# A change to a kernel

A Trainium2 kernel in raw Bass. Each change is traced through the code before it is run; then its result is given, and at the end why.

## The inputs

The reference program's inputs, by name, type and shape:

~~~text
x: float32 [32, 128, 512]
ctx_2048: float32 [32, 128, 512]
mask_Bx1xSxS2_ff0: float32 [32, 1, 128, 128]
L0_xattn_Wq: float32 [512, 512]
L0_xattn_bq: float32 [512]
L0_xattn_Wk: float32 [512, 128]
L0_xattn_bk: float32 [128]
L0_xattn_Wv: float32 [512, 128]
L0_xattn_bv: float32 [128]
L0_xattn_Wo: float32 [512, 512]
L0_xattn_bo: float32 [512]
L0_xattn_gamma: float32 [512]
L0_xattn_beta: float32 [512]
L1_xattn_ln1_w: float32 [512]
L1_xattn_ln1_b: float32 [512]
L1_xattn_ln2_w: float32 [512]
L1_xattn_ln2_b: float32 [512]
L1_xattn_maa_x: float32 [512]
L1_xattn_maa_w1: float32 [512, 160]
L1_xattn_maa_w2: float32 [5, 32, 512]
L1_xattn_maa_stack: float32 [5, 512]
L1_xattn_time_decay: float32 [512]
L1_xattn_decay_w1: float32 [512, 64]
L1_xattn_decay_w2: float32 [64, 512]
L1_xattn_faaaa: float32 [32, 16]
L1_xattn_Wr: float32 [512, 512]
L1_xattn_Wk: float32 [512, 512]
L1_xattn_Wv: float32 [512, 512]
L1_xattn_Wg: float32 [512, 512]
L1_xattn_Wo: float32 [512, 512]
L1_xattn_gn_w: float32 [512]
L1_xattn_gn_b: float32 [512]
L1_xattn_ffn_maa_k: float32 [512]
L1_xattn_ffn_maa_r: float32 [512]
L1_xattn_ffn_Wk: float32 [512, 512]
L1_xattn_ffn_Wr: float32 [512, 512]
L1_xattn_ffn_Wv: float32 [512, 512]
~~~

## The kernel

This version passes the check below. Parts that the changes do not touch are left out, as marked.

~~~python
from contextlib import ExitStack
import concourse.bass as bass
from concourse import mybir
P = 128
B, L, E = 32, 128, 512
NC = E // P
NB = 2
G = B // NB
T = NB * L
KVH, NH, HD = 8, 32, 16
GRP = NH // KVH
HC = P // HD
MAA, DEC = 32, 64
EPS0, EPS = 1e-6, 1e-5
# ... lines 15 to 20 stand in the diff
for _n, _w in (("bq", 4), ("bk", 1), ("ln1_w", 4), ("ln1_b", 4), ("ln2_w", 4), ("ln2_b", 4), ("maa_x", 4),
               ("maa", 20), ("td", 4), ("u", 4), ("gn_w", 4), ("gn_b", 4), ("mk", 4), ("mr", 4)):
    COLS[_n] = (sum(w for _, w in COLS.values()), _w)
NCOL = sum(w for _, w in COLS.values())
MIX = [1, 3, 0, 2, 4]
UNIT_D = [0, 4, 1, 5, 2, 6, 3, 7]
UNITS = NC * len(UNIT_D)
SLOTS = 6
SCORES = NB * 2 * NC
class Signal:
    def __init__(self, sem, per, by=1):
        self.sem, self.per, self.by = sem, per, by
    def after(self, g, n):
        return (g * self.per + n) * self.by
# ... lines 35 to 37 left out
        for key, bank in jobs:
# ... lines 39 to 41 left out
    def of(self, key):
        return self.place[key][0]
    def earlier(self, key, g):
        k, n = self.place[key]
        return g * self.uses[k] + n
    def through(self, key, g):
        return self.earlier(key, g) + 1
def due(value):
    return not isinstance(value, int) or value > 0
def ring(jobs, banks):
    return [(key, banks[n % len(banks)]) for n, key in enumerate(jobs)]
def attention_slots():
    slots = {}
# ... lines 55 to 63 stand in the diff
        if n % 4 == 3:
            k = n // 4
            at(s + 4, "values", k)
            if k % 2:
                at(s + 4, "gather", k // 2)
                at(s + 5, "project", k // 2)
                for name, after in (("norm0", 6), ("apply0", 7), ("affine0", 7), ("norm1", 9), ("apply1", 10)):
                    at(s + after, name, k // 2)
    s += 11
    at(s, "turn_n", 0), at(s, "turn_n", 1), at(s + 1, "shift", 0), at(s + 3, "low", 0)
# ... lines 74 to 80 stand in the diff
            ("B", "proj", 2), ("D", "turn_m", 0), ("D", "turn_m", 1), ("D", "shift2", 0), ("B", "mix", 4),
            ("B", "proj", 3), ("D", "ffn_k", 0), ("D", "ffn_k", 1), ("D", "ffn_r", 0), ("D", "ffn_r", 1),
            ("D", "ffn_v", 0), ("D", "ffn_v", 1), ("B", "keep", 0), ("B", "proj", 4)]
NO_PRODUCT = ("norm", "values", "gather", "norm0", "apply0", "affine0", "norm1", "apply1", "shift")
def x_jobs():
    a = [(s[0], s[1]) for slot in A_SLOTS for s in slot if s[0] not in NO_PRODUCT]
    b = []
    for sec, name, n in DB_STEPS:
        if sec == "B" and name == "mix":
            b += [("mix", 2 * n), ("mix", 2 * n + 1)]
        if sec == "B" and name == "proj":
            b += [("tdecay", 0)] if n == 0 else []
            b += [("proj", 2 * n), ("proj", 2 * n + 1)]
    return ring(a + b, [0, 1, 2, 4])
def y_jobs():
    c = [(("state_v", u), 5 + u % 2) for u in range(UNITS)] + [(("readout", h), 7) for h in range(NC)]
    d = [(name, n) for sec, name, n in DB_STEPS if sec == "D" and name not in ("groupnorm", "norm2", "apply2", "shift2")]
    return c + ring(d, [5, 6, 7])
def build(nc, x, ctx, mask, w, out):
    XB, YB = Banks(x_jobs()), Banks(y_jobs())
    ctxs = ExitStack()
    with ctxs:
        def sb(name, shape):
            return ctxs.enter_context(nc.sbuf_tensor(name, [P] + list(shape), F32))
        def sem(name):
            return ctxs.enter_context(nc.semaphore(name))
        wq, wk, wv, wo = sb("wq", [NC, E]), sb("wk", [NC, P]), sb("wv", [NC, P]), sb("wo", [NC, E])
        w1, w2s, dw1 = sb("w1", [NC, 5 * MAA]), sb("w2s", [E]), sb("dw1", [NC, DEC])
        low2 = sb("low2", [E])
        big = {n: sb(n, [NC, E]) for n in ("wr", "wkk", "wvv", "wg", "wo2", "fk", "fr", "fv")}
        rows = sb("rows", [3 * E + P])
        bo_r, gam_r, bet_r, bv_r = (rows[:, 0:E], rows[:, E:2 * E], rows[:, 2 * E:3 * E], rows[:, 3 * E:])
        cols = sb("cols", [NCOL])
# ... lines 114 to 120 stand in the diff
        bqn, bkm = sb("bqn", [NC]), sb("bkm", [2])
        def col(name, c):
            o = COLS[name][0] + c
            return cols[:, o:o + 1]
        xin, keep = sb("xin", [NB, E]), sb("keep", [NB, E])
        cin, nmask, s0 = sb("cin", [NB, E]), sb("nmask", [NB, L]), sb("s0", [NC, NB, HD])
        kbd, vpad = sb("kbd", [NB, KVH, L]), sb("vpad", [NB, KVH, 32])
        prev, prev2 = sb("prev", [NC, NB, 2]), sb("prev2", [NC, NB])
# ... lines 129 to 136 stand in the diff
        vs = sb("vs", [T])
        U = sb("shared", [8464])
        at = [0]
        def view(n, pattern=None, **k):
            ap = U[:, at[0]:at[0] + n]
            at[0] += n
            assert at[0] <= 8464
            return ap.rearrange(pattern, **k) if pattern else ap
        xT = view(NC * T, "p (c b t) -> p c b t", c=NC, b=NB)
        cT = view(NC * T, "p (c b t) -> p c b t", c=NC, b=NB)
        qT = view(NC * T, "p (c b t) -> p c b t", c=NC, b=NB)
        pr = view(4 * 4 * L, "p (s j t) -> p s j t", s=4, j=4)
        pT = view(4 * NC * L, "p (j c t) -> p j c t", j=4, c=NC)
        oT = view(NB * NC * L, "p (b c t) -> p b c t", b=NB, c=NC)
        at[0] = 0
        lnb = view(NB * E, "p (b e) -> p b e", b=NB)
        xnT = view(NC * NB * (L + 1), "p (c b t) -> p c b t", c=NC, b=NB)
# ... lines 154 to 156 left out
        mnT = view(NC * NB * (L + 1), "p (c b t) -> p c b t", c=NC, b=NB)
# ... lines 158 to 160 left out
        e1 = lnb.rearrange("p b e -> p (b e)").rearrange("p (c b t) -> p c b t", c=NC, b=NB)
        gth = e1
        kk = mnT.rearrange("p c b t -> p (c b t)")[:, 0:NC * T].rearrange("p (c b t) -> p c b t", c=NC, b=NB)
        stf = st.ap().rearrange("p s n -> p (s n)") if hasattr(st, "ap") else st[:].rearrange("p s n -> p (s n)")
        sq = stf[:, 0:NC * T].rearrange("p (c n) -> p c n", c=NC)
        ln2 = stf[:, 0:NB * E].rearrange("p (b e) -> p b e", b=NB)
        sx2 = stf[:, NC * T:2 * NC * T].rearrange("p (c b t) -> p c b t", c=NC, b=NB)
        bank = [ctxs.enter_context(nc.psum_tensor(f"bank{n}", [P, 512], F32)) for n in range(8)]
        filled = [sem(f"bank{n}_filled") for n in range(8)]
        emptied = [sem(f"bank{n}_emptied") for n in range(8)]
        loaded_w = [sem(f"loaded_w{n}") for n in range(4)]
# ... lines 172 to 188 left out
        rows2 = Signal(sem("prev_row_before_ln2"), 1)
        st_n = [Signal(sem(f"ln{n}_stats"), NB) for n in range(3)]
        ag_n = [Signal(sem(f"ln{n}_aggr"), NB) for n in range(3)]
        rs_n = [Signal(sem(f"ln{n}_var_eps"), NB) for n in range(3)]
        pw_n = [Signal(sem(f"ln{n}_rstd"), NB) for n in range(3)]
        ap_n = [Signal(sem(f"ln{n}_applied"), NB) for n in range(3)]
        gammad = Signal(sem("gamma_done"), NB)
        betad = Signal(sem("beta_done"), NB)
        shifted = Signal(sem("shifted"), 1)
# ... lines 198 to 203 stand in the diff
        first = Signal(sem("first_state"), UNITS)
        outer = Signal(sem("outer_done"), UNITS)
        scanned = Signal(sem("scan_done"), UNITS)
        weighed = Signal(sem("state_times_r"), UNITS)
        summed = Signal(sem("state_summed"), UNITS // 2)
        rk_done = Signal(sem("r_times_k"), NC)
        diag = Signal(sem("diag_done"), NC)
        squared = Signal(sem("squared"), 2)
        newton = Signal(sem("newton"), 11)
# ... lines 213 to 231 left out
        block = ctxs.enter_context(nc.Block())
        @block.sync
        def _(sp):
# ... lines 235 to 248 left out
            def load_s(g):
                if due(first.after(g, 0)):
                    sp.wait_ge(first.sem, first.after(g, 0))
                src = sg[g][:, 2 * E:2 * E + HD * E].rearrange("b (c p d) -> p c b d", c=NC, p=P)
# ... lines 253 to 258 left out
            def wload(n, dst, src):
                sp.dma_start(dst, src).then_inc(loaded_w[n], 16)
            load_c(0)
            wload(0, consts[:], w["consts"])
            wload(0, cols[:], w["columns"])
            wload(0, rows[:], w["rows"].to_broadcast([P, 3 * E + P]))
            sp.dma_start(xin[:], xg[0]).then_inc(loaded_x.sem, 16)
            for dst, n in ((wk, "wk"), (wv, "wv"), (wq, "wq"), (wo, "wo")):
                wload(1, dst[:], w[n].rearrange("(c p) n -> p c n", p=P))
            sp.dma_start(nmask[:], mg[0]).then_inc(loaded_m.sem, 16)
            wload(2, w1[:], w["w1"].rearrange("(c p) n -> p c n", p=P))
            wload(2, w2s[:], w["w2"][0:P, :])
            wload(2, low2[2 * MAA:3 * MAA, :], w["w2"][P:P + MAA, :])
            wload(2, low2[0:DEC, :], w["dw2"])
            wload(2, dw1[:], w["dw1"].rearrange("(c p) n -> p c n", p=P))
# ... lines 274 to 280 stand in the diff
            load_c(1)
            load_m(1)
            load_x(1)
            def turn(i):
                load_c(i + 2)
                load_m(i + 2)
                load_s(i + 1)
                store(i)
                load_x(i + 2)
            turn(0)
# ... lines 291 to 297 left out
        W_COUNT = [3 * 16, 4 * 16, 9 * 16, 6 * 16]
# ... lines 299 to 309 left out
        def _(pe):
            mm, tr = nc.tensor.matmul, nc.tensor.transpose
            def turn_x(g, b):
                if b == 0:
                    pe.wait_ge(loaded_x.sem, loaded_x.after(g, 1))
                bi = XB.of(("turn_x", b))
                ps = bank[bi]
                if due(XB.earlier(("turn_x", b), g)):
                    pe.wait_ge(emptied[bi], XB.earlier(("turn_x", b), g))
# ... lines 319 to 331 left out
            def key(g, _):
# ... lines 333 to 337 left out
                for c in range(NC):
                    last = mm(ps[:, 0:T], wk[:, c, :], cT[:, c], start=c == 0, stop=c == NC - 1)
                last.then_inc(filled[bi], 1)
            def value(g, _):
# ... lines 342 to 345 left out
                for b in range(NB):
                    for c in range(NC):
                        last = mm(ps[:, b * P:(b + 1) * P], cT[:, c, b, :], wv[:, c, :],
                                  start=c == 0, stop=c == NC - 1)
                last.then_inc(filled[bi], 1)
            def query(g, p):
                if p == 0:
                    pe.wait_ge(emptied[XB.of(("turn_x", 1))], XB.through(("turn_x", 1), g))
                bi = XB.of(("query", p))
                ps = bank[bi]
                if due(XB.earlier(("query", p), g)):
                    pe.wait_ge(emptied[bi], XB.earlier(("query", p), g))
                for q in range(2):
                    c = 2 * p + q
                    for e in range(NC):
                        last = mm(ps[:, q * T:(q + 1) * T], wq[:, e, c * P:(c + 1) * P], xT[:, e],
                                  start=e == 0, stop=e == NC - 1)
                last.then_inc(filled[bi], 1)
            def score(g, n):
# ... lines 365 to 367 left out
                if n in (0, 2):
                    pe.wait_ge(emptied[XB.of(("query", n // 2))], XB.through(("query", n // 2), g))
# ... lines 370 to 373 left out
                mm(ps[:], qT[:, c, b, :], kbd[:, b, 4 * half:4 * half + 4, :],
# ... lines 375 to 384 left out
            def values(g, k):
# ... lines 386 to 392 left out
                for j in (0, 2, 1, 3):
                    h = 4 * half + j
                    r = 32 * (h // 2)
                    last = mm(bank[3][r:r + 32, :], vpad[:, b, h, :], pT[:, j], start=h % 2 == 0, stop=h % 2 == 1)
                last.then_inc(valued.sem, 1)
            def project(g, b):
# ... lines 399 to 403 left out
                for c in range(NC):
                    last = mm(ps[:], oT[:, b, c, :], wo[:, c, :], start=c == 0, stop=c == NC - 1)
                last.then_inc(filled[bi], 1)
            A = dict(turn_x=turn_x, turn_c=turn_c, key=key, value=value, query=query, score=score,
                     turn_p=turn_p, values=values, project=project)
            def spread(g, u):
                h, d = u // 8, UNIT_D[u % 8]
                if u == 0:
                    pe.wait_ge(emptied[XB.of(("proj", 7))], XB.through(("proj", 7), g))
                bi = YB.of(("state_v", u))
                ps = bank[bi]
# ... lines 415 to 421 stand in the diff
                bi = YB.of(("readout", h))
                ps = bank[bi]
                if due(YB.earlier(("readout", h), g)):
                    pe.wait_ge(emptied[bi], YB.earlier(("readout", h), g))
                mm(ps[:, T:2 * T], ublk[:, h, :], rk[:, h % 2, :], start=True, stop=True).then_inc(filled[bi], 1)
            def reduce(g, q):
                m, h = q % 4, q // 4
                if m == 0:
                    bonus(g, h)
                pe.wait_ge(weighed.sem, weighed.after(g, 2 * q + 2))
                ps = bank[7]
                for u in (2 * q, 2 * q + 1):
                    for s in range(2):
                        d = UNIT_D[u % 8] + 8 * s
                        o = 24 - 8 * (d % 4)
                        last = mm(ps[32 * (d // 4):32 * (d // 4) + 32, 0:T], ebase[:, o:o + 32],
                                  st[:, u % SLOTS, s * T:(s + 1) * T], start=m == 0, stop=m == 3)
                last.then_inc(summed.sem, 1)
            def ca(gc, ga):
                if gc is None:
                    pe.wait_ge(loaded_w[0], W_COUNT[0])
                for s in range(CA_SLOTS):
                    if gc is not None and s < UNITS:
                        spread(gc, s)
                    if gc is not None and s >= 4 and s % 2 == 0 and (s - 4) // 2 < UNITS // 2:
                        reduce(gc, (s - 4) // 2)
                    if ga is not None and s < len(A_SLOTS):
                        for name, n in A_SLOTS[s]:
                            if gc is None and name == "key":
                                pe.wait_ge(loaded_w[1], W_COUNT[1])
                            if gc is None and name == "low":
                                pe.wait_ge(loaded_w[2], W_COUNT[2])
# ... lines 454 to 471 left out
            def low(g, _):
# ... lines 473 to 477 left out
                for c in range(NC):
                    mm(ps[:, 0:T], w1[:, c, 0:P], x5[:, 0, c], start=c == 0, stop=c == NC - 1)
                for c in range(NC):
                    last = mm(ps[64:96, T:2 * T], w1[:, c, P:P + MAA], x5[:, 0, c], start=c == 0, stop=c == NC - 1)
                last.then_inc(filled[bi], 1)
            def mix(g, k):
# ... lines 484 to 486 left out
                for p in range(2):
                    bi = XB.of(("mix", 2 * k + p))
                    ps = bank[bi]
                    if due(XB.earlier(("mix", 2 * k + p), g)):
                        pe.wait_ge(emptied[bi], XB.earlier(("mix", 2 * k + p), g))
                    for q in range(2):
                        c = 2 * p + q
                        if f < 4:
                            last = mm(ps[:, q * T:(q + 1) * T], w2s[:, c * P:(c + 1) * P], th[:, f, :],
                                      start=True, stop=True)
                        else:
                            last = mm(ps[:, q * T:(q + 1) * T], low2[64:96, c * P:(c + 1) * P], th5[64:96, :],
                                      start=True, stop=True)
                    last.then_inc(filled[bi], 1)
            def proj(g, k):
                pe.wait_ge(mixed.sem, mixed.after(g, 2 * k + 2))
                if k == 0:
# ... lines 504 to 507 left out
                    for c in range(NC):
                        last = mm(ps[0:DEC, 0:T], dw1[:, c, :], x5[:, 0, c], start=c == 0, stop=c == NC - 1)
                    last.then_inc(filled[bi], 1)
                    pe.wait_ge(emptied[XB.of(("tdecay", 0))], XB.through(("tdecay", 0), g))
                    for p in range(2):
                        bi = XB.of(("proj", p))
                        ps = bank[bi]
                        if due(XB.earlier(("proj", p), g)):
                            pe.wait_ge(emptied[bi], XB.earlier(("proj", p), g))
                        for q in range(2):
                            c = 2 * p + q
                            last = mm(ps[:, q * T:(q + 1) * T], low2[0:DEC, c * P:(c + 1) * P], dt[0:DEC, :],
# ... lines 520 to 523 left out
                for p in range(2):
                    bi = XB.of(("proj", 2 * k + p))
                    ps = bank[bi]
                    if due(XB.earlier(("proj", 2 * k + p), g)):
                        pe.wait_ge(emptied[bi], XB.earlier(("proj", 2 * k + p), g))
                    for q in range(2):
                        c = 2 * p + q
                        for e in range(NC):
                            last = mm(ps[:, q * T:(q + 1) * T], wt[:, e, c * P:(c + 1) * P], x5[:, k % 2, e],
                                      start=e == 0, stop=e == NC - 1)
                    last.then_inc(filled[bi], 1)
            def mean(g, p):
                pe.wait_ge(emptied[YB.of(("readout", 2 * p + 1))], YB.through(("readout", 2 * p + 1), g))
                bi = YB.of(("mean", p))
                ps = bank[bi]
                if due(YB.earlier(("mean", p), g)):
                    pe.wait_ge(emptied[bi], YB.earlier(("mean", p), g))
                for q in range(2):
                    last = mm(ps[:, q * T:(q + 1) * T], meanb, att[:, 2 * p + q, :], start=True, stop=True)
                last.then_inc(filled[bi], 1)
            def var(g, _):
                pe.wait_ge(squared.sem, squared.after(g, 2))
                bi = YB.of(("var", 0))
                ps = bank[bi]
                if due(YB.earlier(("var", 0), g)):
                    pe.wait_ge(emptied[bi], YB.earlier(("var", 0), g))
                for c in range(NC):
                    last = mm(ps[32 * c:32 * c + 32, 0:T], meanb[:, 0:32], sq[:, c, :], start=True, stop=True)
                last.then_inc(filled[bi], 1)
            def spread_rstd(g, p):
# ... lines 554 to 558 left out
                for q in range(2):
                    last = mm(ps[:, q * T:(q + 1) * T], bsel[:, 2 * p + q, :], dg[:, 0, :], start=True, stop=True)
                last.then_inc(filled[bi], 1)
            def out_(g, b):
# ... lines 563 to 567 left out
                for c in range(NC):
                    last = mm(ps[:], att[:, c, b * P:(b + 1) * P], big["wo2"][:, c, :], start=c == 0, stop=c == NC - 1)
# ... lines 570 to 582 left out
            def ffn_k(g, p):
# ... lines 584 to 588 left out
                for q in range(2):
                    c = 2 * p + q
                    for e in range(NC):
                        last = mm(ps[:, q * T:(q + 1) * T], big["fk"][:, e, c * P:(c + 1) * P], xk[:, e],
                                  start=e == 0, stop=e == NC - 1)
                last.then_inc(filled[bi], 1)
            def ffn_r(g, b):
# ... lines 596 to 600 left out
                for c in range(NC):
                    last = mm(ps[:], xr[:, c, b, :], big["fr"][:, c, :], start=c == 0, stop=c == NC - 1)
                last.then_inc(filled[bi], 1)
            def ffn_v(g, b):
# ... lines 605 to 608 left out
                    pe.wait_ge(emptied[bi], YB.earlier(("ffn_v", b), g))
                for c in range(NC):
                    last = mm(ps[:], kk[:, c, b, :], big["fv"][:, c, :], start=c == 0, stop=c == NC - 1)
                last.then_inc(filled[bi], 1)
            BD = dict(turn_n=turn_n, low=low, mix=mix, proj=proj, mean=mean, var=var, spread=spread_rstd, out=out_, turn_m=turn_m,
                      ffn_k=ffn_k, ffn_r=ffn_r, ffn_v=ffn_v)
            def db(gd, gb):
                for sec, name, n in DB_STEPS:
                    g = gd if sec == "D" else gb
                    if g is not None and name in BD:
# ... lines 619 to 624 stand in the diff
            fn = nc.scalar.activation
            def evac_turn(name, dst):
                def step(g, b):
                    if b == 0 and name == "turn_c":
                        if due(XB.through(("proj", 9), g - 1)):
                            act.wait_ge(emptied[XB.of(("proj", 9))], XB.through(("proj", 9), g - 1))
                        if due(final.after(g - 1, 0)):
                            act.wait_ge(final.sem, final.after(g - 1, 0))
                    bi = XB.of((name, b))
                    ps = bank[bi]
                    act.wait_ge(filled[bi], XB.through((name, b), g))
                    fn(dst[:, :, b, :], ps[:].rearrange("p (c t) -> p c t", c=NC), ACT.Copy).then_inc(emptied[bi], 1)
                return step
            def key(g, _):
# ... lines 639 to 643 left out
                for h in range(KVH):
                    r = slice(32 * (h // 2), 32 * (h // 2) + 32)
                    last = fn(kbd[r, :, h, :], ps[r, 0:T].rearrange("p (b t) -> p b t", b=NB), ACT.Identity,
                              bias=bkm[r, h % 2:h % 2 + 1], scale=parity[r, h % 2:h % 2 + 1])
                last.then_inc(emptied[bi], 1)
            def query(g, p):
                bi = XB.of(("query", p))
                ps = bank[bi]
                act.wait_ge(filled[bi], XB.through(("query", p), g))
                for q in range(2):
                    c = 2 * p + q
                    last = fn(qT[:, c], ps[:, q * T:(q + 1) * T].rearrange("p (b t) -> p b t", b=NB), ACT.Identity,
                              bias=bqn[:, c:c + 1], scale=-0.25)
                last.then_inc(emptied[bi], 1)
            def score(g, n):
                act.wait_ge(emptied[XB.of(("score", n))], XB.through(("score", n), g))
                for j in range(4):
                    last = fn(pr[:, n % 4, j, :], pr[:, n % 4, j, :], ACT.Exp, bias=least[:, n, j:j + 1], scale=-1.0,
                              accum_out=rsum[:, n, j:j + 1])
                last.then_inc(exped.sem, 1)
            def turn_p(g, n):
# ... lines 665 to 670 left out
                fn(pT[:, :, n % 4, :], ps[:].rearrange("p (j t) -> p j t", j=4), ACT.Copy).then_inc(emptied[bi], 1)
            def gather(g, b):
                act.wait_ge(valued.sem, valued.after(g, 2 * b + 2))
                fn(oT[:, b], bank[3][:].rearrange("p (c t) -> p c t", c=NC), ACT.Copy).then_inc(gathered.sem, 1)
            A = dict(turn_x=evac_turn("turn_x", xT), turn_c=evac_turn("turn_c", cT), key=key, query=query,
                     score=score, turn_p=turn_p, gather=gather)
            def ca(gc, ga):
                if gc is None:
                    act.wait_ge(zeroed, 1)
                    act.wait_ge(derived, 1)
                if ga is None:
# ... lines 682 to 690 left out
            def turn_n(g, p):
# ... lines 692 to 694 left out
                for q in range(2):
                    c = 2 * p + q
                    last = fn(xnT[:, c, :, 1:], halves(ps, q), ACT.Identity, bias=col("ln1_b", c),
                              scale=col("ln1_w", c))
                last.then_inc(emptied[bi], 1)
            def low(g, _):
# ... lines 701 to 703 left out
                for f in range(4):
                    r = slice(32 * f, 32 * f + 32)
                    fn(th[r, f, :], ps[r, 0:T], ACT.Tanh)
                fn(th5[64:96, :], ps[64:96, T:2 * T], ACT.Tanh).then_inc(emptied[bi], 1)
                act.wait_ge(emptied[XB.of(("low", 0))], XB.through(("low", 0), g))
                act.sem_inc(tanhed.sem, 1)
            def keep_x1(g, _):
# ... lines 711 to 713 left out
                for b in range(NB):
                    fn(keep[:, b, :], xin[:, b, :], ACT.Copy).then_inc(kept.sem, 1)
            def proj(g, k):
                if k == 0:
# ... lines 718 to 720 left out
                    fn(dt[0:DEC, :], ps[0:DEC, 0:T], ACT.Tanh).then_inc(emptied[bi], 1)
                    if due(YB.through(("readout", NC - 1), g - 1)):
                        act.wait_ge(emptied[YB.of(("readout", NC - 1))], YB.through(("readout", NC - 1), g - 1))
                for p in range(2):
                    bi = XB.of(("proj", 2 * k + p))
                    ps = bank[bi]
                    act.wait_ge(filled[bi], XB.through(("proj", 2 * k + p), g))
                    if k == 0:
                        for q in range(2):
                            last = fn(e1[:, 2 * p + q], halves(ps, q), ACT.Exp, bias=col("td", 2 * p + q))
                        last.then_inc(emptied[bi], 1)
# ... lines 732 to 744 stand in the diff
            def var(g, _):
                for p in range(2):
                    act.wait_ge(emptied[YB.of(("mean", p))], YB.through(("mean", p), g))
                    fn(sq[:, 2 * p:2 * p + 2, :], att[:, 2 * p:2 * p + 2, :], ACT.Square).then_inc(squared.sem, 1)
            def turn_m(g, p):
                bi = YB.of(("turn_m", p))
                ps = bank[bi]
                act.wait_ge(filled[bi], YB.through(("turn_m", p), g))
                for q in range(2):
                    c = 2 * p + q
                    last = fn(mnT[:, c, :, 1:], halves(ps, q), ACT.Identity, bias=col("ln2_b", c),
                              scale=col("ln2_w", c))
                last.then_inc(emptied[bi], 1)
            def ffn_k(g, p):
# ... lines 759 to 763 left out
                fn(v, ps[:], ACT.Relu).then_inc(emptied[bi], 1)
                act.wait_ge(emptied[YB.of(("ffn_k", p))], YB.through(("ffn_k", p), g))
                fn(v, v, ACT.Square).then_inc(ksq.sem, 1)
            def ffn_r(g, b):
# ... lines 768 to 770 left out
                fn(rr[:, b, :], ps[:], ACT.Tanh, scale=0.5).then_inc(emptied[bi], 1)
            BD = dict(turn_n=turn_n, low=low, keep=keep_x1, proj=proj, var=var, turn_m=turn_m, ffn_k=ffn_k,
                      ffn_r=ffn_r)
            def db(gd, gb):
                for sec, name, n in DB_STEPS:
                    g = gd if sec == "D" else gb
                    if g is not None and name in BD:
# ... lines 778 to 780 left out
        def _(pool):
            tt = nc.gpsimd.tensor_tensor
            def turn_x(g, b):
                pool.wait_ge(filled[XB.of(("turn_x", b))], XB.through(("turn_x", b), g))
                if b == 0:
                    pool.wait_ge(loaded_x.sem, loaded_x.after(g, 1))
                tt(xin[:, b, :], xin[:, b, :], bo_r, ALU.add).then_inc(biased.sem, 1)
            def negate(g):
                pool.wait_ge(loaded_m.sem, loaded_m.after(g, 1))
                stand(pool, "pool")
                nc.gpsimd.tensor_scalar(nmask[:], nmask[:], -1.0, 0.0, ALU.mult, ALU.add).then_inc(masked.sem, 1)
            def norm(g, n):
                pool.wait_ge(inverted.sem, inverted.after(g, n + 1))
                v = pr[:, n % 4]
                tt(v, v, rinv[:, n, :].unsqueeze(2).to_broadcast([P, 4, L]), ALU.mult).then_inc(normed.sem, 1)
            def first_state(g, u):
# ... lines 797 to 801 left out
                if u >= SLOTS:
                    pool.wait_ge(summed.sem, summed.after(g, (u - SLOTS) // 2 + 1))
                if u == 0 or u >= SLOTS:
                    stand(pool, "pool")
                dst = st[:, u % SLOTS, :].rearrange("p (d b t) -> p d b t", d=2, b=NB)[:, :, :, 0]
                src = s0[:, h, :, d:d + 9:8].rearrange("p b d -> p d b")
                nc.gpsimd.tensor_copy(dst, src).then_inc(first.sem, 1)
            def r_times_k(g, h):
                if h == 0:
                    pool.wait_ge(emptied[XB.of(("proj", 5))], XB.through(("proj", 5), g))
# ... lines 812 to 817 stand in the diff
                        first_state(gc, s)
                    if gc is not None and s < UNITS and s % 8 == 0:
                        r_times_k(gc, s // 8)
                    if ga is not None and s < len(A_SLOTS):
                        if s == 2:
                            negate(ga)
                        for name, n in A_SLOTS[s]:
                            if name == "turn_x":
                                turn_x(ga, n)
                            if name == "norm":
# ... lines 828 to 830 left out
            def affine0(g, b):
                pool.wait_ge(ap_n[0].sem, ap_n[0].after(g, b + 1))
                tt(xin[:, b, :], xin[:, b, :], gam_r, ALU.mult).then_inc(gammad.sem, 1)
                pool.wait_ge(gammad.sem, gammad.after(g, b + 1))
                tt(xin[:, b, :], xin[:, b, :], bet_r, ALU.add).then_inc(betad.sem, 1)
            def mix(g, k):
                for p in range(2):
                    pool.wait_ge(emptied[XB.of(("mix", 2 * k + p))], XB.through(("mix", 2 * k + p), g))
                    v = x5[:, k % 2, 2 * p:2 * p + 2]
                    tt(v, v, xnT[:, 2 * p:2 * p + 2, :, 1:], ALU.add).then_inc(mixed.sem, 1)
            def inverse_root(n):
                def step(g, b):
                    pool.wait_ge(rs_n[n].sem, rs_n[n].after(g, b + 1))
                    v = rstd[:, n, b:b + 1]
                    tt(v, v, mhalf[:, 0:1], ALU.pow).then_inc(pw_n[n].sem, 1)
                return step
            BD = dict(norm0=inverse_root(0), norm1=inverse_root(1), norm2=inverse_root(2), affine0=affine0, mix=mix)
            def db(gd, gb):
                for sec, name, n in DB_STEPS:
# ... lines 850 to 855 stand in the diff
            nc.gpsimd.memset(mhalf[:], -0.5)
            nc.gpsimd.memset(ws[:], 0.0).then_inc(zeroed, 1)
            pool.wait_ge(zeroed, 1)
            pool.wait_ge(loaded_w[0], W_COUNT[0])
            sections(pool, ca, db)
        @block.vector
        def _(dve):
            tt, ts, stt = nc.vector.tensor_tensor, nc.vector.tensor_scalar, nc.vector.scalar_tensor_tensor
            def key(g, _):
                dve.wait_ge(emptied[XB.of(("turn_c", 1))], XB.through(("turn_c", 1), g))
                nc.vector.tensor_copy(prev[:], cT[:, :, :, 0:2]).then_inc(rows_saved.sem, 1)
            def value(g, _):
# ... lines 868 to 872 left out
                pv = ps[:, 0:T].rearrange("p (b h q d) -> p b h q d", b=NB, q=2, d=HD)
                vp = vpad[:].rearrange("p b (h q) n -> p b h q n", q=2)
                bv = bv_r.rearrange("p (h q d) -> p h q d", q=2, d=HD)
                for q in range(2):
                    last = tt(vp[:, :, :, q, q * HD:(q + 1) * HD], pv[:, :, :, q, :], over(bv[:, :, q, :], NB, 1),
                              ALU.add)
                last.then_inc(emptied[bi], 1)
            def score(g, n):
                if n == 0:
                    dve.wait_ge(masked.sem, masked.after(g, 1))
                    if due(XB.through(("proj", 9), g - 1)):
                        dve.wait_ge(emptied[XB.of(("proj", 9))], XB.through(("proj", 9), g - 1))
# ... lines 885 to 892 left out
                for j in range(4):
                    last = nc.vector.tensor_tensor_reduce(pr[:, n % 4, j, :], ps[:, j * P:(j + 1) * P],
                                                          nmask[:, n // 8, :], 1.0, BIG, ALU.add, ALU.min,
# ... lines 896 to 900 left out
            def project(g, b):
# ... lines 902 to 905 left out
                tt(xin[:, b, :], ps[:], xin[:, b, :], ALU.add).then_inc(emptied[bi], 1)
            A = dict(key=key, value=value, score=score, norm=norm, project=project)
            def outer_(g, u):
                h = u // 8
                if u == 0:
                    dve.wait_ge(emptied[XB.of(("proj", 5))], XB.through(("proj", 5), g))
                    if due(final.after(g, 0)):
                        dve.wait_ge(final.sem, final.after(g, 0))
                if u >= SLOTS:
                    dve.wait_ge(summed.sem, summed.after(g, (u - SLOTS) // 2 + 1))
                bi = YB.of(("state_v", u))
                ps = bank[bi]
                dve.wait_ge(filled[bi], YB.through(("state_v", u), g))
                dst = st[:, u % SLOTS, :].rearrange("p (d b t) -> p d b t", d=2, b=NB)[:, :, :, 1:]
                src = ps[:].rearrange("p (d b t) -> p d b t", d=2, b=NB)[:, :, :, 0:L - 1]
                kv = kT[:, h, :].rearrange("p (b t) -> p b t", b=NB)[:, :, 0:L - 1]
                tt(dst, src, over(kv, 2, 1), ALU.mult).then_inc(emptied[bi], 1)
            def scan(g, u):
                h = u // 8
                if u % 16 == 0:
# ... lines 926 to 934 stand in the diff
                tt(v, v, over(rT[:, u // 8, :], 2, 1), ALU.mult).then_inc(weighed.sem, 1)
            def readout(g, h):
                bi = YB.of(("readout", h))
# ... lines 938 to 944 stand in the diff
                if ga is not None and gc is None:
                    dve.wait_ge(loaded_w[0], W_COUNT[0])
                    o = COLS["bq"][0]
                    ts(bqn[:], cols[:, o:o + NC], -0.25, None, ALU.mult)
                    ts(bkm[:], parity, col("bk", 0), None, ALU.mult)
                    for c in range(NC):
                        last = ts(ublk[:, c, :], headb, col("u", c), None, ALU.mult)
                    last.then_inc(derived, 1)
                    dve.wait_ge(zeroed, 1)
                for s in range(CA_SLOTS):
                    if gc is not None:
                        if s >= 11 and (s - 11) % 8 == 0:
                            readout(gc, (s - 11) // 8)
# ... lines 958 to 963 left out
                    if ga is not None and s < len(A_SLOTS):
# ... lines 965 to 969 left out
            def statistics(g, b, n, src, eps):
# ... lines 971 to 975 left out
                ts(rstd[:, n, b:b + 1], aggr[:, n, b, 1:2], eps, None, ALU.add).then_inc(rs_n[n].sem, 1)
            def apply_norm(g, b, n, src, dst):
                dve.wait_ge(pw_n[n].sem, pw_n[n].after(g, b + 1))
                ts(dst[:, b, :], src[:, b, :], aggr[:, n, b, 0:1], rstd[:, n, b:b + 1], ALU.subtract,
                   ALU.mult).then_inc(ap_n[n].sem, 1)
# ... lines 981 to 993 left out
            def shift(g, _):
                dve.wait_ge(emptied[XB.of(("turn_n", 1))], XB.through(("turn_n", 1), g))
                dve.wait_ge(rows_copied.sem, rows_copied.after(g, 1))
                tt(sx[:], xnT[:, :, :, 0:L], xnT[:, :, :, 1:], ALU.subtract).then_inc(shifted.sem, 1)
                dve.wait_ge(shifted.sem, shifted.after(g, 1))
                for c in range(NC):
                    stt(out=x5[:, 0, c], in0=sx[:, c], scalar=col("maa_x", c), in1=xnT[:, c, :, 1:],
                        op0=ALU.mult, op1=ALU.add).then_inc(mixed0.sem, 1)
            def mix(g, k):
# ... lines 1003 to 1007 left out
                elif k >= 3:
                    dve.wait_ge(filled[XB.of(("proj", 2 * k - 3))], XB.through(("proj", 2 * k - 3), g))
                for p in range(2):
                    bi = XB.of(("mix", 2 * k + p))
                    ps = bank[bi]
                    dve.wait_ge(filled[bi], XB.through(("mix", 2 * k + p), g))
                    for q in range(2):
                        c = 2 * p + q
                        last = stt(out=x5[:, k % 2, c], in0=ps[:, q * T:(q + 1) * T].rearrange(
                            "p (b t) -> p b t", b=NB), scalar=col("maa", f * NC + c), in1=sx[:, c],
                            op0=ALU.add, op1=ALU.mult)
                    last.then_inc(emptied[bi], 1)
            def keep_row(g, _):
# ... lines 1021 to 1026 stand in the diff
                    bi = XB.of(("proj", 2 * k + p))
                    ps = bank[bi]
                    dve.wait_ge(filled[bi], XB.through(("proj", 2 * k + p), g))
                    dve.wait_ge(gate_th.sem, gate_th.after(g, p + 1))
                    stt(out=gT[:, 2 * p:2 * p + 2, :], in0=gth[:, 2 * p:2 * p + 2].rearrange(
                        "p c b t -> p c (b t)"), scalar=1.0, in1=ps[:].rearrange("p (c n) -> p c n", c=2),
                        op0=ALU.add, op1=ALU.mult).then_inc(emptied[bi], 1)
            def mean(g, p):
                dve.wait_ge(emptied[YB.of(("readout", 2 * p + 1))], YB.through(("readout", 2 * p + 1), g))
                bi = YB.of(("mean", p))
                ps = bank[bi]
                dve.wait_ge(filled[bi], YB.through(("mean", p), g))
                v = att[:, 2 * p:2 * p + 2, :]
                tt(v, v, ps[:].rearrange("p (c n) -> p c n", c=2), ALU.subtract).then_inc(emptied[bi], 1)
            def var(g, _):
                y, h = dg[:, 0, :], dg[:, 1, :]
                bi = YB.of(("var", 0))
                ps = bank[bi]
                dve.wait_ge(filled[bi], YB.through(("var", 0), g))
                ts(vs[:], ps[:, 0:T], EPS, None, ALU.add).then_inc(emptied[bi], 1)
                dve.wait_ge(emptied[bi], YB.through(("var", 0), g))
                ts(h.bitcast(I32), vs[:].bitcast(I32), 1, None, ALU.logical_shift_right).then_inc(newton.sem, 1)
                dve.wait_ge(newton.sem, newton.after(g, 1))
                ts(y.bitcast(I32), h.bitcast(I32), -1.0, float(0x5F3759DF), ALU.mult, ALU.add).then_inc(newton.sem, 1)
                for n in range(3):
                    dve.wait_ge(newton.sem, newton.after(g, 3 * n + 2))
                    tt(h, y, y, ALU.mult).then_inc(newton.sem, 1)
                    dve.wait_ge(newton.sem, newton.after(g, 3 * n + 3))
                    stt(out=h, in0=h, scalar=-0.5, in1=vs[:], op0=ALU.mult, op1=ALU.mult).then_inc(newton.sem, 1)
                    dve.wait_ge(newton.sem, newton.after(g, 3 * n + 4))
                    stt(out=y, in0=h, scalar=1.5, in1=y, op0=ALU.add, op1=ALU.mult).then_inc(newton.sem, 1)
            def groupnorm(g, _):
                pair = [slice(0, 2), slice(2, 4)]
                for p in range(2):
# ... lines 1061 to 1063 left out
                    tt(att[:, pair[p], :], att[:, pair[p], :], ps[:].rearrange("p (c n) -> p c n", c=2),
                       ALU.mult).then_inc(emptied[bi], 1)
                for p in range(2):
                    dve.wait_ge(emptied[YB.of(("spread", p))], YB.through(("spread", p), g))
                    for c in (2 * p, 2 * p + 1):
                        last = ts(att[:, c, :], att[:, c, :], col("gn_w", c), col("gn_b", c), ALU.mult, ALU.add)
                    last.then_inc(gn_af.sem, 1)
                for p in range(2):
                    dve.wait_ge(gn_af.sem, gn_af.after(g, p + 1))
                    dve.wait_ge(emptied[XB.of(("proj", 8 + p))], XB.through(("proj", 8 + p), g))
                    stt(out=att[:, pair[p], :], in0=gT[:, pair[p], :], scalar=0.5, in1=att[:, pair[p], :],
                        op0=ALU.mult, op1=ALU.mult).then_inc(gated.sem, 1)
            def out_(g, b):
# ... lines 1077 to 1081 left out
                tt(keep[:, b, :], ps[:], keep[:, b, :], ALU.add).then_inc(emptied[bi], 1)
# ... lines 1083 to 1092 left out
            def shift2(g, _):
                dve.wait_ge(emptied[YB.of(("turn_m", 1))], YB.through(("turn_m", 1), g))
                dve.wait_ge(rows2.sem, rows2.after(g, 1))
                tt(sx2[:], mnT[:, :, :, 0:L], mnT[:, :, :, 1:], ALU.subtract).then_inc(shifted2.sem, 1)
                dve.wait_ge(shifted2.sem, shifted2.after(g, 1))
                for dst, name, sig in ((xk, "mk", mixk), (xr, "mr", mixr)):
                    for c in range(NC):
                        stt(out=dst[:, c], in0=sx2[:, c], scalar=col(name, c), in1=mnT[:, c, :, 1:],
                            op0=ALU.mult, op1=ALU.add).then_inc(sig.sem, 1)
            def ffn_v(g, b):
# ... lines 1103 to 1106 left out
                stt(out=rr[:, b, :], in0=rr[:, b, :], scalar=1.0, in1=ps[:], op0=ALU.add,
                    op1=ALU.mult).then_inc(emptied[bi], 1)
                dve.wait_ge(emptied[YB.of(("ffn_v", b))], YB.through(("ffn_v", b), g))
                stt(out=keep[:, b, :], in0=rr[:, b, :], scalar=0.5, in1=keep[:, b, :], op0=ALU.mult,
                    op1=ALU.add).then_inc(final.sem, 1)
            BD = dict(norm0=norm0, apply0=apply0, norm1=norm1, apply1=apply1, norm2=norm2, apply2=apply2, shift=shift, mix=mix, keep=keep_row, proj=proj, mean=mean, var=var, groupnorm=groupnorm,
                      out=out_, shift2=shift2, ffn_v=ffn_v)
            def db(gd, gb):
                for sec, name, n in DB_STEPS:
                    g = gd if sec == "D" else gb
                    if g is not None and name in BD:
                        BD[name](g, n)
            sections(dve, ca, db)
def kernel(**inputs):
# ... lines 1121 to 1128 left out
    def values_first(m):
        s = m.shape[:-1]
        return np.swapaxes(m.reshape(*s, NC, HC, HD), -1, -2).reshape(*s, E)
    def query_order(m):
        s = m.shape[:-1]
        return np.swapaxes(m.reshape(*s, KVH, GRP, HD), -3, -2).reshape(*s, E)
# ... lines 1135 to 1144 left out
    meanb = (p[:, None] % HC == p[None] % HC).astype(f) / f(HD)
    headb = (p[:, None] // HD == p[None] % HC).astype(f)
    parity = (p[:, None] // HD % 2 == np.arange(2)[None]).astype(f)
    ebase = (p[:, None] // HD == np.arange(56)[None] - 24).astype(f)
    consts = np.concatenate([ident, meanb, headb, parity, ebase], axis=1)
    sel = (p[:, None, None] == np.arange(HD)[None, :, None] * HC + p[None, None] // HD).astype(f)
    bsel = (p[:, None, None] == 32 * np.arange(NC)[None, :, None] + p[None, None] % HC).astype(f)
    host = {
        "x": a["x"], "ctx": a["ctx_2048"], "mask": a["mask_Bx1xSxS2_ff0"],
        "consts": consts, "columns": columns, "rows": rows, "sel": sel, "bsel": bsel,
# ... lines 1155 to 1165 left out
    out = nc.dram_tensor("out", (B, L, E), F32, kind="ExternalOutput").ap()
# ... lines 1167 to 1170 left out
~~~

## The check

Each version is built for the chip and then run in the instruction-level simulator with its race detector on. The run must end, and the outputs must be finite and agree with the reference within bounds. A version can fail by a data race, a semaphore race, a deadlock, NaN or inf, wrong values, a read of memory that it has not written, or a refusal by the build. The simulator fills memory that was never written with NaN and refuses most reads of bytes that still belong to an earlier tile.

## Change 1, to the kernel above

~~~diff
--- before.py
+++ after.py
@@ -15,6 +15,7 @@
 BIG = 3.4e38
 F32 = mybir.dt.float32
 I32 = mybir.dt.int32
+F32R = mybir.dt.float32r
 ALU = mybir.AluOpType
 ACT = mybir.ActivationFunctionType
 COLS = {}
@@ -55,9 +56,9 @@
     def at(s, *step):
         slots.setdefault(s, []).append(step)
     at(0, "turn_c", 0), at(0, "turn_c", 1), at(1, "key", 0), at(1, "value", 0)
-    at(2, "turn_x", 0), at(2, "turn_x", 1), at(3, "query", 0), at(3, "query", 1)
+    at(2, "turn_x", 0), at(2, "turn_x", 1), at(3, "query", 0), at(4, "query", 1)
     for n in range(SCORES):
-        s = 4 + 3 * n // 4
+        s = 5 + 3 * n // 4
         at(s, "score", n)
         at(s + 2, "norm", n)
         at(s + 3, "turn_p", n)
@@ -74,7 +75,7 @@
     return [slots.get(s, []) for s in range(max(slots) + 1)]
 A_SLOTS = attention_slots()
 CA_SLOTS = max(len(A_SLOTS), UNITS + 6)
-DB_STEPS = [("D", "mean", 0), ("D", "mean", 1), ("B", "mix", 0), ("D", "var", 0), ("B", "mix", 1),
+DB_STEPS = [("B", "mix", 0), ("D", "mean", 0), ("D", "mean", 1), ("B", "mix", 1), ("D", "var", 0),
             ("B", "proj", 0), ("D", "spread", 0), ("D", "spread", 1), ("D", "groupnorm", 0), ("B", "mix", 2),
             ("B", "proj", 1), ("D", "out", 0), ("D", "out", 1), ("D", "norm2", 0), ("D", "norm2", 1), ("D", "apply2", 0),
             ("D", "apply2", 1), ("B", "mix", 3),
@@ -114,7 +115,7 @@
         consts = sb("consts", [P + P + P + 2 + 56])
         ident, meanb, headb = consts[:, 0:P], consts[:, P:2 * P], consts[:, 2 * P:3 * P]
         parity, ebase = consts[:, 3 * P:3 * P + 2], consts[:, 3 * P + 2:3 * P + 58]
-        sel = sb("sel", [HD, P])
+        sel = ctxs.enter_context(nc.sbuf_tensor("sel", [P, HD, P], F32R))
         ublk = sb("ublk", [NC, P])
         bsel = sb("bsel", [NC, P])
         mhalf = sb("mhalf", [NB])
@@ -129,8 +130,10 @@
         least, rsum, rinv = sb("least", [SCORES, 4]), sb("rsum", [SCORES, 4]), sb("rinv", [SCORES, 4])
         stats, aggr, rstd = sb("stats", [3, NB, 6]), sb("aggr", [3, NB, 2]), sb("rstd", [3, NB])
         th, th5 = sb("th", [4, T]), sb("th5", [T])
-        rT, kT, vT, gT = sb("rT", [NC, T]), sb("kT", [NC, T]), sb("vT", [NC, T]), sb("gT", [NC, T])
-        ws = sb("ws", [NC, 2, NB, L])
+        rT, kT, gT = sb("rT", [NC, T]), sb("kT", [NC, T]), sb("gT", [NC, T])
+        v_hi = ctxs.enter_context(nc.sbuf_tensor("v_hi", [P, NC, T], F32R))
+        v_lo = ctxs.enter_context(nc.sbuf_tensor("v_lo", [P, NC, T], F32R))
+        ws = sb("ws", [NC, NB, L])
         st = sb("st", [SLOTS, 2 * T])
         rk, dg = sb("rk", [2, T]), sb("dg", [2, T])
         att = sb("att", [NC, T])
@@ -198,6 +201,9 @@
         mixed0 = Signal(sem("maa_x_mixed"), NC)
         tanhed = Signal(sem("low_tanh"), 1)
         mixed = Signal(sem("mix_done"), 10)
+        sel_ready = sem("sel_in_its_type")
+        v_rounded = Signal(sem("v_hi_done"), 2)
+        v_joined = Signal(sem("v_hi_plus_lo"), NC)
         decayed = Signal(sem("decay_done"), NC)
         kept = Signal(sem("x1_kept"), NB)
         gate_th = Signal(sem("gate_tanh"), 2)
@@ -274,7 +280,7 @@
             for n in ("wr", "wkk", "wvv", "wg"):
                 wload(2, big[n][:], w[n].rearrange("(c p) n -> p c n", p=P))
             load_s(0)
-            wload(3, sel[:], w["sel"])
+            wload(3, stf[:, 0:HD * P].rearrange("p (d n) -> p d n", d=HD), w["sel"])
             wload(3, bsel[:], w["bsel"])
             for n in ("wo2", "fk", "fr", "fv"):
                 wload(3, big[n][:], w[n].rearrange("(c p) n -> p c n", p=P))
@@ -415,7 +421,9 @@
                 if due(YB.earlier(("state_v", u), g)):
                     pe.wait_ge(emptied[bi], YB.earlier(("state_v", u), g))
                 for q in range(2):
-                    last = mm(ps[:, q * T:(q + 1) * T], sel[:, d + 8 * q, :], vT[:, h, :], start=True, stop=True)
+                    mm(ps[:, q * T:(q + 1) * T], sel[:, d + 8 * q, :], v_hi[:, h, :], start=True, stop=False)
+                    last = mm(ps[:, q * T:(q + 1) * T], sel[:, d + 8 * q, :], v_lo[:, h, :],
+                              start=False, stop=True)
                 last.then_inc(filled[bi], 1)
             def bonus(g, h):
                 pe.wait_ge(rk_done.sem, rk_done.after(g, h + 1))
@@ -619,6 +627,7 @@
                         BD[name](g, n)
                 if gd is None:
                     pe.wait_ge(loaded_w[3], W_COUNT[3])
+                    pe.wait_ge(sel_ready, 1)
             sections(pe, ca, db)
         @block.scalar
         def _(act):
@@ -732,13 +741,11 @@
                         act.wait_ge(emptied[XB.of(("proj", p))], XB.through(("proj", p), g))
                         for q in range(2):
                             c = 2 * p + q
-                            for s in range(2):
-                                last = fn(ws[:, c, s, :, 1:], e1[:, c, :, 0:L - 1], ACT.Exp, scale=-1.0)
-                            last.then_inc(decayed.sem, 1)
+                            fn(ws[:, c, :, 1:], e1[:, c, :, 0:L - 1], ACT.Exp, scale=-1.0).then_inc(decayed.sem, 1)
                     elif k < 4:
-                        dst = (rT, kT, vT)[k - 1]
+                        dst = (rT, kT, v_hi)[k - 1]
                         fn(dst[:, 2 * p:2 * p + 2, :], ps[:].rearrange("p (c n) -> p c n", c=2),
-                           ACT.Copy).then_inc(emptied[bi], 1)
+                           ACT.Copy).then_inc(v_rounded.sem if k == 3 else emptied[bi], 1)
                     else:
                         fn(gth[:, 2 * p:2 * p + 2].rearrange("p c b t -> p (c b t)"), ps[:], ACT.Tanh,
                            scale=0.5).then_inc(gate_th.sem, 1)
@@ -812,6 +819,12 @@
                 if h >= 2:
                     pool.wait_ge(filled[YB.of(("readout", h - 2))], YB.through(("readout", h - 2), g))
                 tt(rk[:, h % 2, :], rT[:, h, :], kT[:, h, :], ALU.mult).then_inc(rk_done.sem, 1)
+                if h == 0:
+                    pool.wait_ge(emptied[XB.of(("proj", 7))], XB.through(("proj", 7), g))
+                if h >= 2:
+                    pool.wait_ge(emptied[YB.of(("readout", h - 2))], YB.through(("readout", h - 2), g))
+                tt(dg[:, h % 2, :], v_hi[:, h, :].bitcast(F32), v_lo[:, h, :].bitcast(F32),
+                   ALU.add).then_inc(v_joined.sem, 1)
             def ca(gc, ga):
                 for s in range(CA_SLOTS):
                     if gc is not None and s < UNITS:
@@ -850,6 +863,9 @@
                     g = gd if sec == "D" else gb
                     if g is not None and name in BD:
                         BD[name](g, n)
+                if gd is None:
+                    pool.wait_ge(loaded_w[3], W_COUNT[3])
+                    nc.gpsimd.tensor_copy(sel[:], stf[:, 0:HD * P].rearrange("p (d n) -> p d n", d=HD)).then_inc(sel_ready, 1)
             nc.gpsimd.memset(kbd[:], 0.0)
             nc.gpsimd.memset(vpad[:], 0.0)
             nc.gpsimd.memset(th[:], 0.0)
@@ -926,9 +942,11 @@
                     dve.wait_ge(decayed.sem, decayed.after(g, 2 * (u // 16) + 2))
                 dve.wait_ge(emptied[YB.of(("state_v", u))], YB.through(("state_v", u), g))
                 dve.wait_ge(first.sem, first.after(g, u + 1))
-                v = st[:, u % SLOTS, :]
-                nc.vector.tensor_tensor_scan(v, ws[:, h].rearrange("p d b t -> p (d b t)"), v, 0.0,
-                                             ALU.mult, ALU.add).then_inc(scanned.sem, 1)
+                for s in range(2):
+                    v = st[:, u % SLOTS, s * T:(s + 1) * T]
+                    last = nc.vector.tensor_tensor_scan(v, ws[:, h].rearrange("p b t -> p (b t)"), v, 0.0,
+                                                        ALU.mult, ALU.add)
+                last.then_inc(scanned.sem, 1)
             def weigh(g, u):
                 dve.wait_ge(scanned.sem, scanned.after(g, u + 1))
                 v = st[:, u % SLOTS, :].rearrange("p (d n) -> p d n", d=2)
@@ -938,7 +956,8 @@
                 ps = bank[bi]
                 dve.wait_ge(filled[bi], YB.through(("readout", h), g))
                 dve.wait_ge(summed.sem, summed.after(g, 4 * h + 4))
-                tt(dg[:, h % 2, :], ps[:, T:2 * T], vT[:, h, :], ALU.mult).then_inc(diag.sem, 1)
+                dve.wait_ge(v_joined.sem, v_joined.after(g, h + 1))
+                tt(dg[:, h % 2, :], ps[:, T:2 * T], dg[:, h % 2, :], ALU.mult).then_inc(diag.sem, 1)
                 dve.wait_ge(diag.sem, diag.after(g, h + 1))
                 tt(att[:, h, :], ps[:, 0:T], dg[:, h % 2, :], ALU.add).then_inc(emptied[bi], 1)
             def ca(gc, ga):
@@ -1021,6 +1040,15 @@
                 dve.wait_ge(rows_saved.sem, rows_saved.after(g, 1))
                 nc.vector.tensor_copy(prev2[:], prev[:, :, :, 0]).then_inc(row_kept.sem, 1)
             def proj(g, k):
+                if k == 3:
+                    for p in range(2):
+                        bi = XB.of(("proj", 2 * k + p))
+                        ps = bank[bi]
+                        dve.wait_ge(filled[bi], XB.through(("proj", 2 * k + p), g))
+                        dve.wait_ge(v_rounded.sem, v_rounded.after(g, p + 1))
+                        pair = slice(2 * p, 2 * p + 2)
+                        tt(v_lo[:, pair, :], ps[:].rearrange("p (c n) -> p c n", c=2),
+                           v_hi[:, pair, :].bitcast(F32), ALU.subtract).then_inc(emptied[bi], 1)
                 if k < 4:
                     return
                 for p in range(2):
~~~

### Trace

1. The hunks, in order.
 - `F32R` is named.
 - A slots: query 1 moves from slot 3 to 4; scores start at 5.
 - `DB_STEPS`: B mix 0 goes ahead of both D means, B mix 1 ahead of D var.
 - `sel` becomes F32R, same shape.
 - `vT` becomes `v_hi`, `v_lo` (F32R); `ws` loses its factor 2.
 - New semaphores: `sel_ready`, `v_rounded` (2), `v_joined` (4).
 - The `sel` DMA lands in `stf[:, 0:2048]`.
 - `spread` issues a hi and a lo matmul per half bank.
 - PE waits `sel_ready`.
 - ACT writes `ws` once per c, and `v_hi` with `v_rounded` instead of `emptied`.
 - Pool joins v_hi+v_lo into `dg` in `r_times_k`, and copies `sel` at the end of the first db.
 - DVE scans twice, `readout` reads `dg` in place, and `proj` k=3 writes `v_lo` and empties the bank.

2. Space. `vT` was 4·256·4 = 4096 bytes per partition and two tensors now take 8192, so +4096. `ws` was 4·2·2·128·4 = 8192 and is now 4096, so -4096. `sel` stays 16·128·4 = 8192. The net change is zero.

3. A slots. Ring order in `x_jobs` is still query 0, query 1, score 0. Score n sits at 5+3n//4: 5, 5, 6, 7, and n=15 at 16. The values step for n=15 is at 20, and `s += 11` gives 27, with low at 30. That is below CA_SLOTS = max(len, 38), so nothing is cut off. Scores 0 and 2 wait `emptied` of query 0 and 1, both from earlier slots. All engines walk the same slot list, so the shift adds no backward wait.

4. DB order. Y-ring order is still mean 0, mean 1, var, and X-ring order is mix 0, mix 1. Could mix 0 have leaned on a wait in mean? Its matmuls follow `low` on PE, where matmuls complete in program order, and DVE mix waits `filled`, so x5[:,0] is no longer being read by `low`. Mean touches `att` and a Y bank, neither belonging to mix. PE and DVE both take the new order and ACT has no mix, so no crossed waits appear. The hidden lines at the start of the mix bodies are not guessed at.

5. `sel`. Who writes its bytes under that name? Pool: `tensor_copy(sel[:], stf...)` after `loaded_w[3]` ≥ 96. The loads are sel, bsel, wo2, fk, fr, fv = 6·16 = 96. The slice of 2048 fits in 6·512 = 3072 floats of `st`. A copy into F32R is an engine write in that type, and selectors of 0 and 1 survive rounding. PE waits `sel_ready` ≥ 1 before the first spread.

6. Could something overwrite the staged `sel`? D steps, which use `sq`, `ln2` and `sx2`, do not run when gd is None. DVE `outer_` writes `st` only after `filled` from a spread, which follows `sel_ready`. Pool's `first_state` u=0 comes later on the same queue, with `stand(pool, "pool")` before it; the body of `stand` is not printed. The same partitions belong to the same Q7 core in both instructions, and the Trainium skill (GPSIMD Engine Reference) says a core starts N+1 only after its own share of N. The write after read is therefore ordered.

7. Matmul pair in `spread`. For q=0, hi has start=True on columns 0:256 and lo adds. For q=1, start=True clears the bank's bits while half 0 is already complete; its data stays. The q=1 lo finds bits set by its hi and adds. The PSUM page of the Trainium skill says that first_mm clears bits, not data, so both halves are right. Both operands are F32R and the output is fp32. The value is v_hi + v_lo with the residual rounded again, so the error is far below that of a single rounding.

8. `v_hi` and `v_lo` production. ACT proj 6, 7: `v_rounded` reaches 2g+1, 2g+2. DVE waits `filled` and `v_rounded.after(g, p + 1)`, subtracts with one PSUM and one SBUF input, and increments `emptied[bi]` once. The bank total per job remains one. Do two engines read one bank together? For p=0 DVE starts after ACT's read finished, and ACT has moved to the other ring bank. PE refills only after `emptied`. `spread` u=0 waits `emptied` of proj 7, which follows both DVE subtractions and, through them, both ACT writes. No race is left there.

9. Reuse for g+1. ACT proj 0 waits the `emptied` of readout 3 of g. That readout waited `v_joined.after(g, 4)`, so pool's reads are finished, and DVE had taken all state_v fills, so PE's reads are finished. DVE's own `v_lo` write follows the same readout in its queue. ACT's overwrite of `v_hi` is covered too.

10. `dg`, now written by two engines. Pool h=0 waits `emptied` of proj 7 through g. Can D(g-1) still be using `dg`? DVE steps var and groupnorm of g-1 precede its proj 3 of g in `DB_STEPS`, and groupnorm consumes the spread fills, hence PE has read `dg[:, 0]`. h=1 follows h=0 on pool. h=2 and 3 wait `emptied` of readout 0 and 1, whose increment sits on the instruction that last reads `dg[:, h % 2]`. `readout` h waits `v_joined` 4g+h+1 before its in-place multiply, then `diag`, then the add. D(g) var writes `dg` after all readouts. Each handover is closed.

11. Deadlock through those waits. Pool at s=16 waits readout 0, which DVE issues at s=11 needing summed 4 (PE reduce 3 at s=10) and pool's h=0 join at s=0. Pool at s=24 waits readout 1 at s=19. At s=15 pool's first_state needs summed 5, reduce 4 at s=12. Dependencies run from later slots to earlier ones. DVE at proj 3 needs ACT at proj 3, which depends on no later DVE step.

12. Scan. `ws` is zeroed at t=0 of each batch, and ACT writes t=1..127 with one increment per c, 4 per g, as `decayed` has NC. Half s of a slot is `s*T:(s+1)*T` = (b t), 256 elements, matching `ws[:, h]` of 2·128. ws=0 at t=0 restarts each batch, so splitting with initial 0.0 gives the old numbers. `scanned` sits on the second scan; DVE is strict FIFO and the halves are disjoint, and `weigh` waits it.

13. Nothing found fails. The riskiest access is pool's early write of `dg[:, 0]`, closed by `pool.wait_ge(emptied[XB.of(("proj", 7))], ...)` because DVE now makes that increment after groupnorm. The remaining doubt lies in F32R acceptance and unprinted lines. The forecast is a pass.

Verdict before the run: it passes the check (chance of passing: 83 in 100).

### Result

The version failed with a data race.

~~~text
RaceCondition: Single-core race (core 0)
WRITE(st) without proper synchronization with prior op READ(st) which is Pool instruction #48, but this WRITE is only synchronized with Pool instructions through #43.
Prior Instruction I-3393 :  PL TensorCopy wait:S[loaded_w3]>=96 out=[dt.float32r@sel_set:[[2048, 128], [1, 2048]]] in=[dt.float32@st_set:[[3072, 128], [1, 2048]]]  update:S[sel_in_its_type]++1
Current Instruction I-3396 :  PL TensorCopy out=[dt.float32@st_set:[[3072, 128], [128, 4]]] in=[dt.float32@s0_set:[[128, 128], [8, 2], [16, 2]]]  update:S[first_state]++1
~~~

## Trying a fix

The message pairs two Pool instructions. The prior one, #48, is the new `tensor_copy(sel[:], ...)`: it waits for `loaded_w3` >= 96 and reads elements 0 to 2047 of `st`. The current one is `first_state` for u = 0, writing elements 0, 128, 256 and 384 of `st`; its ordering reaches Pool only through #43. Step 6 saw this pair and excused it by queue order and Q7 core ownership, but the check wants a semaphore. `sel_ready` is incremented by the copy and awaited by PE alone. `stand(pool, "pool")` evidently does not cover the copy. The staged 2048 elements span slots 0 to 3 of 512 each, so u = 1, 2 and 3 write there too, and u = 1 and 2 repeat the slip. Pool must await its own copy. Directly after the copy, one wait covers all four writes; DVE's writes already follow PE's wait through `filled`.

~~~diff
--- before.py
+++ after.py
@@ -867,4 +867,5 @@
                     pool.wait_ge(loaded_w[3], W_COUNT[3])
                     nc.gpsimd.tensor_copy(sel[:], stf[:, 0:HD * P].rearrange("p (d n) -> p d n", d=HD)).then_inc(sel_ready, 1)
+                    pool.wait_ge(sel_ready, 1)
             nc.gpsimd.memset(kbd[:], 0.0)
             nc.gpsimd.memset(vpad[:], 0.0)
~~~

The wait puts completion of the copy before every later Pool write to `st`. It adds no cycle: the copy needs only `loaded_w[3]` at 96, and its single increment raises `sel_ready` to 1, which also satisfies PE. No count or space total changes. The remaining risk is a second fault that the first hid, in the hand-offs of `dg`, `v_hi` and `v_lo` or in the accumulating matmul pair; those waits recount correctly, so a pass is likely. Chance of passing: 86 in 100.

The patched version passed the check.

The pass confirms the missing Pool wait as the cause and shows no second fault behind it; the patched version was not run on a chip. The patch cures the fault for the check: the added line gives the later writes of `st` a real completion edge. The remark on `stand` concerns a body that is not printed and rests on the message.

## Why change 1 failed

The rule comes from the message: program order on Pool does not count as order between two of its instructions, so the later write needs a completion wait. Before the change the DMA filled `sel` directly, and no Pool instruction read `st` for it.

On the chip, both operands start at partition 0 and cover 128 partitions, so each Q7 core rewrites only partitions that it read itself.

On a chip. Only the checker objects to this; by the code and the pages no harm to the result on a chip follows (not run).

The trace in hindsight. Step 6 went wrong in closing the pair with "The write after read is therefore ordered". Its same-core argument concerns the chip; the check is a race detector that asks for a semaphore edge. The printed code showed how Pool treats dependencies on itself: `affine0` increments `gammad` and then has `pool.wait_ge(gammad.sem, ...)` on the same queue, for the same full partitions, before its second `tt`. The startup memsets are likewise followed by `pool.wait_ge(zeroed, 1)`.

Step 13 then named Pool's early write of `dg[:, 0]` as the riskiest access, although the new read of `st` beside an old write on the same engine was riskier. The other counts hold: 96 for `loaded_w[3]`, net space zero, and the slots in step 11. The patched version keeps those lines.

To carry over. When a change adds a Pool instruction that reads a buffer which later Pool instructions write, look, before the write, for an explicit Pool drain or for a Pool wait on that instruction's own semaphore or on one whose increment is itself ordered after its completion. An argument that the same Q7 core serves the same partitions speaks for the chip and does not satisfy the race detector.
